# A change to a kernel

A Trainium2 kernel in raw Bass. Each change is traced through the code before it is run; then its result is given, and at the end why.

## The inputs

From the reference program:

~~~python
kernel_name = 'mk_lm_tower_d1_tok_ids768_r4_3e7bb3'
~~~

The reference program's inputs, by name, type and shape:

~~~text
x: int32 [64, 128]
fside_BSS_adj_cooc: float32 [64, 128, 128]
itok_BS_1_30519: int32 [64, 128]
fside_BSS_adj_het: float32 [64, 128, 128]
itok_BS_0_30521: int32 [64, 128]
fside_BSS_adj_isg: float32 [64, 128, 128]
itok_BS_1_30520: int32 [64, 128]
L0_tok_word_emb: float32 [30522, 192]
L0_tok_pos_emb: float32 [128, 192]
L0_tok_W_cooc: float32 [16, 192]
L0_tok_b_cooc: float32 [16]
L0_tok_W_het: float32 [16, 192]
L0_tok_b_het: float32 [16]
L0_tok_W_isg: float32 [16, 192]
L0_tok_b_isg: float32 [16]
L0_tok_W_proj: float32 [192, 240]
L0_tok_b_proj: float32 [192]
L0_tok_ln_gamma: float32 [192]
L0_tok_ln_beta: float32 [192]
L0_attn_w1: float32 [16, 3]
L0_attn_b1: float32 [16]
L0_attn_w2: float32 [16, 16]
L0_attn_b2: float32 [16]
L0_attn_w3: float32 [192, 16]
L0_attn_b3: float32 [192]
L0_attn_freq: float32 [16]
L0_attn_deltas_abs: float32 [192]
L0_attn_bias: float32 [192]
L0_ffn_Wr: float32 [8, 192]
L0_ffn_Wi: float32 [8, 768, 192]
L0_ffn_bi: float32 [8, 768]
L0_ffn_Wo: float32 [8, 192, 768]
L0_ffn_bo: float32 [8, 192]
~~~

## The kernel

This version passes the check below. Parts that the changes do not touch are left out, as marked.

~~~python
from contextlib import ExitStack
import concourse.bass as bass
from concourse import mybir
B, S, D = 64, 128, 192
V = 30522
GRAPHS, GD = 3, 16
E, F = 8, 768
D0 = 128
D1 = D - D0
PG = D1 + GRAPHS * GD
Q = 4
NQ = B // Q
FC = F // 128
WI, WO = 2 * F, FC * D
WE = WI + WO
UP, DOWN = WI + FC, WO + D
BLOB = UP + DOWN
XROW = 2 * D + 4
TS = 256
NT = (2 * B * S + E * (TS - 1)) // TS
NC = NT * TS // 128
CC = 8
NCH = D // CC
RING = 4
KG = GRAPHS * Q
QG = 4
GRP = QG * Q
NG = NQ // QG
XR = D // D1
HC = D // 2
PIECES = ((0, 8), (8, 24), (32, 32))
GROUPS = ((0, 32), (32, 32))
HALF = B // 2
W3 = 3
WB = 2
ROUNDS = -(-NT // WB)
AHEAD = 3
RX = 4
TG = 16
TB = B // TG
PICKS = 2 * TB
ID_0 = float((127 + 7 - B) * S)
NFFT = 2 * S
EPS_TOK, EPS_LN = 1e-12, 1e-5
TWO_PI = 6.283185307179586
C1 = 6.28125
C2 = 0.0019350051879882812
C3 = TWO_PI - C1 - C2
MAGIC = 12582912.0
SPARE = TS
def tower(nc, t, out):
    fp32, bf16, i32, u32 = mybir.dt.float32, mybir.dt.bfloat16, mybir.dt.int32, mybir.dt.uint32
    ALU, ACT, AX = mybir.AluOpType, mybir.ActivationFunctionType, mybir.AxisListType
    ctx = ExitStack()
    with ctx:
        def sb(name, shape, dt=fp32):
            return ctx.enter_context(nc.sbuf_tensor(name, shape, dt))
        def sem(name):
            return ctx.enter_context(nc.semaphore(name))
        def repeat(ap, at, n):
            dims = [list(d) for d in ap.ap]
            dims.insert(at, [0, n])
            return bass.AP(tensor=ap.tensor, offset=ap.offset, ap=dims)
        def reverse(ap):
            dims = [list(d) for d in ap.ap]
            step, n = dims[-1]
            dims[-1] = [-step, n]
            return bass.AP(tensor=ap.tensor, offset=ap.offset + step * (n - 1), ap=dims)
        def after(eng, semaphore, value):
            if not isinstance(value, int) or value > 0:
                eng.wait_ge(semaphore, value)
        def steps(eng, n, body, first=1, last=0):
            for it in range(first):
                body(it)
            with eng.Fori(first, n - last) as it:
                body(it)
            for it in range(n - last, n):
                body(it)
        out_rows = out[0:B * S, :].rearrange("(b s) d -> b s d", s=S)
        kpad_d = nc.dram_tensor("kpad_d", (D, NFFT), fp32).ap()
        xtab_d = nc.dram_tensor("xtab_d", (B * S, XROW // 2), fp32).ap()
        blob_d = nc.dram_tensor("blob_d", (E, 128, BLOB), fp32).ap()
        def parts(room):
            up_w, down_w = room[:, 0:UP], room[:, UP:BLOB]
            return (up_w[:, 0:WI // 2].bitcast(bf16), up_w[:, WI // 2:WI].bitcast(bf16), up_w[:, WI:UP],
                    down_w[:, 0:WO // 2].bitcast(bf16), down_w[:, WO // 2:WO].bitcast(bf16), down_w[:, WO:DOWN])
        ident = sb("ident", [128, 128])
        identb = sb("identb", [128, 128], bf16)
        tri = sb("tri", [128, 128], bf16)
        ones_b = sb("ones_b", [128, 128], bf16)
        zero_f = sb("zero_f", [128, 2, D])
        iota_f = sb("iota_f", [128, 256])
        iota_r = sb("iota_r", [128, NC, 2], bf16)
        cst = sb("cst", [128, 128 + 128 + 256 + 128 + 1 + NC + 2 * TG])
        powers = cst[:, 641 + NC:641 + NC + 2 * TG].rearrange("p (k g) -> p k g", k=2)
        mean_w = sb("mean_w", [128, Q])
        cs = sb("cs", [128, 2, KG])
        ids_i = sb("ids_i", [128, 1 + GRAPHS, B], i32)
        wp0 = sb("wp0", [128, D])
        wp1 = sb("wp1", [PG, D])
# ... lines 101 to 134 left out
        U = U_room[:, 0:D * B]
# ... lines 136 to 152 left out
        def carve(n):
            at[0] += n
            assert at[0] <= 2 * GRAPHS * Q * D
            return rt[:, at[0] - n:at[0]]
        oh = carve(2 * E * B).rearrange("p (k b e) -> p k b e", k=2, e=E)
        sl = carve(E * B).rearrange("p (b e) -> p b e", e=E)
        ohb = sb("ohb", [128, E * B], bf16)
        cum = sb("cum", [128, E * B], bf16)
        def of_group(room, g):
            first, n = GROUPS[g]
            return room[:, E * first:E * (first + n)].rearrange("p (e b) -> p e b", e=E)
        cnt = carve(4 * E).rearrange("p (a e) -> p a e", a=4)
        slot = carve(2 * B)
        sloti = carve(3 * 2 * B).bitcast(i32).rearrange("p (a k b) -> p a k b", a=3, k=2)
        slq = sb("slq", [128, TG, 2, TB], bf16)
        slp = sb("slp", [128, TG, 2, TB], bf16)
        cnti = sb("cnti", [128, 2, E], i32)
        row_k = sb("row_k", [128, NC])
        row_o = carve(NC)
        id_f = carve(NC)
        id_g = sb("id_g", [128, NC], i32)
        id_s = sb("id_s", [128, NC], i32)
        eidr = carve(1)
        eid = sb("eid", [1, NT], i32)
        tp = old_adj[:, 0:2 * CC * 128].rearrange("p (a c t) -> p a c t", a=2, c=CC)
        seg = wst[:, 1600:1600 + E * HALF].rearrange("p (e b) -> p e b", e=E)
        hot_p = wst[:, 0:1024].bitcast(bf16).rearrange("p (a m n i) -> p a m n i", a=2, m=PICKS // 2, i=2)
        hot_q = old_adj[:, 0:NC * PICKS].bitcast(bf16).rearrange("p (a m n i) -> p a m n i", a=2, m=PICKS // 2, i=2)
        hot_s = old_adj[:, NC * PICKS:2 * NC * PICKS].bitcast(bf16).rearrange("p (a m n i) -> p a m n i", a=2, m=PICKS // 2, i=2)
        def sums(i):
            return bank[5 + i // 2][:, (i % 2) * NC:(i % 2 + 1) * NC]
        wbuf = [U_room[:, w * BLOB:(w + 1) * BLOB] for w in range(WB)]
        flat = Hs[:, :, :].rearrange("p b d -> p (b d)")
        at_h = [0]
        def carve_h(n):
            at_h[0] += n
            assert at_h[0] <= D * B
            return flat[:, at_h[0] - n:at_h[0]]
        hf = [carve_h(FC * TS).rearrange("p (f n) -> p f n", f=FC) for _ in range(W3)]
        hh = [carve_h(FC * TS // 2).bitcast(bf16).rearrange("p (f n) -> p f n", f=FC) for _ in range(W3)]
        hl = [carve_h(FC * TS // 2).bitcast(bf16).rearrange("p (f n) -> p f n", f=FC) for _ in range(W3)]
        yo = carve_h(RX * 2 * D).rearrange("p (a h d) -> p a h d", a=RX, h=2)
        xg_f = blob[:, 0:RX * XROW].rearrange("p (a h x) -> p a h x", a=RX, h=2)
        xs = wst[:, 0:2 * 2 * D].bitcast(bf16).rearrange("p (a h x) -> p a h x", a=2, h=2)
        xgT = blob[:, RX * XROW:RX * XROW + W3 * 3 * TS // 2].bitcast(bf16).rearrange("p (a c n) -> p a c n", a=W3, c=3)
        wk = sb("wk", [128, W3, 2])
        bank = [ctx.enter_context(nc.psum_tensor(f"bank{i}", [128, 512], fp32)) for i in range(8)]
# ... lines 200 to 214 left out
        pool_turn = sem("pool_turn")
# ... lines 216 to 240 left out
        xrow_out = sem("xrow_out")
        h_out = sem("h_out")
        xn_t = sem("xn_t")
        var_ready = sem("var_ready")
# ... lines 245 to 262 left out
        table = sem("table")
        ids_done = sem("ids_done")
        wi_in = [sem(f"wi_in{w}") for w in range(WB)]
        wo_in = [sem(f"wo_in{w}") for w in range(WB)]
        xg_in = [sem(f"xg_in{x}") for x in range(RX)]
        x_hi = sem("x_hi")
        x_lo = sem("x_lo")
        xg_t = sem("xg_t")
        xgT_ready = sem("xgT_ready")
        up = sem("up")
        gelu = sem("gelu")
        hid = sem("hid")
        down = sem("down")
        biased = sem("biased")
        yo_ready = sem("yo_ready")
        scat = [sem(f"scat{h}") for h in range(2)]
        block = ctx.enter_context(nc.Block())
        N_LOADS = 17
        def store_expert(eng, e):
            eng.wait_ge(w_lo, e + 1)
            eng.dma_start(blob_d[bass.ds(e, 1), :, :].rearrange("e p x -> p (e x)"), blob[:, :]).then_inc(w_out, 16)
        @block.sync
        def _(sp):
            n = [0]
            def load(dst, src):
                n[0] += 1
                sp.dma_start(dst, src).then_inc(loaded, 16)
            sp.dma_start(ids_i[:, :, :], t["ids"].rearrange("p (j b) -> p j b", j=1 + GRAPHS)).then_inc(ids_in, 16)
            load(cst[:, :], t["cst"])
            load(wp0[:, :], t["WpT"][0:D0, :])
            load(wp1[:, :], t["WpT"][D0:D0 + PG, :])
            load(pos[:, :], t["pos"])
            load(bproj[:, :], t["b_proj"].partition_broadcast(128))
            load(scale_shift[:, :], t["gamma_beta"].partition_broadcast(128))
# ... lines 297 to 309 left out
            load(net[0:3, 19 + D:35 + D + S], t["net_in"])
            assert n[0] == N_LOADS, n[0]
            def load_adj(i, p):
                for j in range(GRAPHS):
                    sp.dma_start(adj_s[:, p, j, :, :].rearrange("p r h -> p (r h)"),
                                 t["adj"][j][bass.ds(i * Q, Q), :, :].rearrange("b (c r) h -> (b c) (r h)", r=Q)).then_inc(adj_in[p], 16)
            def load_expert(e):
                sp.dma_start(wst[:, :], t["wsrc"][bass.ds(e, 1), :, :].rearrange("e p x -> p (e x)")).then_inc(w_in, 16)
                bi, bo = parts(blob)[2], parts(blob)[5]
                sp.dma_start(bi, t["bi"][bass.ds(e, 1), :, :].rearrange("e p x -> p (e x)")).then_inc(w_in, 16)
                sp.dma_start(bo,
                              t["bo"][bass.ds(e, 1), :, :].rearrange("e o x -> o (e x)").to_broadcast([128, D])).then_inc(w_in, 16)
# ... lines 322 to 324 left out
            with sp.Fori(0, NQ // 2 - 1) as it:
# ... lines 326 to 328 left out
                sp.wait_ge(w_out, 16 * (it + 1))
                sp.sem_inc(sp_turn, 1)
                load_expert(it + 1)
            sp.wait_ge(kready, 2)
# ... lines 333 to 335 left out
            def load_toep(c, s):
                src = bass.AP(tensor=kpad_d.tensor, offset=c * (CC * NFFT), ap=[[1, 128], [NFFT, CC], [1, 128]])
                sp.dma_start(toep[:, s, :, :], src).then_inc(toep_in[s], 16)
# ... lines 339 to 342 left out
            with sp.Fori(1, NCH // RING) as it:
                for s in range(RING):
                    sp.wait_ge(turned, it * RING + s + 1 - RING)
                    load_toep(it * RING + s, s)
            def store_rows(g):
                sp.dma_start(out_rows[bass.ds(g * GRP, GRP), :, :].rearrange("b s d -> s b d"),
                             Hs[:, bass.ds(g * GRP, GRP), :]).then_inc(h_out, 16)
            def store_inputs(g):
                sp.wait_ge(wts_done, g // 2 + 1)
                sp.sem_inc(sp_turn, 1)
                sp.wait_ge(ln_done, QG * (g + 1))
                sp.sem_inc(sp_turn, 1)
                sp.dma_start(xtab_d[bass.ds(g * (GRP * S), GRP * S), :].rearrange("(b s) x -> s b x", s=S),
                             xrow_f[:, bass.ds(g * GRP, GRP), :]).then_inc(xrow_out, 16)
            sp.wait_ge(cast_done, 1)
            sp.dma_start(out[B * S:B * S + SPARE, :].rearrange("(a p) d -> p a d", a=2),
                         zero_f[:, :, :]).then_inc(h_out, 16)
            sp.wait_ge(conv_read, NCH)
            for g in range(NG):
                store_rows(g)
            for g in range(NG):
                store_inputs(g)
            sp.wait_ge(w_out, 16 * E)
            sp.wait_ge(xrow_out, 16 * NG)
            sp.wait_ge(eid_done, 1)
            def expert(q):
                return sp.value_load(eid[0:1, bass.ds(q, 1)], min_val=0, max_val=E - 1)
            def load_up(e, w):
                sp.dma_start(wbuf[w][:, 0:UP], blob_d[bass.ds(e, 1), :, 0:UP].rearrange("e p x -> p (e x)")).then_inc(wi_in[w], 16)
            def load_down(e, w):
                sp.dma_start(wbuf[w][:, UP:BLOB], blob_d[bass.ds(e, 1), :, UP:BLOB].rearrange("e p x -> p (e x)")).then_inc(wo_in[w], 16)
            for w in range(WB):
                load_up(expert(w), w)
                load_down(expert(w), w)
            def reload_up(q, w):
                e, held = expert(q), expert(q - WB)
                sp.wait_ge(gelu, FC // 2 * (q - WB + 1))
                sp.sem_inc(sp_turn, 1)
                with sp.If(e != held):
                    load_up(e, w)
                with sp.Else():
                    sp.sem_inc(wi_in[w], 16)
            def reload_down(q, w):
                e, held = expert(q), expert(q - WB)
                sp.wait_ge(biased, q - WB + 1)
                sp.sem_inc(sp_turn, 1)
                with sp.If(e != held):
                    load_down(e, w)
                with sp.Else():
                    sp.sem_inc(wo_in[w], 16)
            def reload(it):
                for w in range(WB):
                    q = WB * it + w
                    if isinstance(q, int) and q >= NT:
                        break
                    reload_up(q, w)
                    if not (isinstance(q, int) and q == WB):
                        reload_down(q - 1, 1 - w)
            reload(1)
            with sp.Fori(2, ROUNDS - 1) as it:
                reload(it)
            reload(ROUNDS - 1)
            reload_down(NT - 1, (NT - 1) % WB)
            sp.wait_ge(h_out, 16 * (NG + 1))
            for h in range(2):
                sp.wait_ge(scat[h], 16 * NT)
        @block.gpsimd
        def _(pool):
            def gathers(i):
                p = i % 2
                if i > 0:
                    pool.wait_ge(ev_in[1 - p][1], 16 * Q * ((i - 1) // 2 + 1))
                after(pool, emb_t, i - 1)
                for b in range(Q):
                    pool.indirect_dma_start(emb_g[:, p, b, :], None, t["word_emb"],
                                            bass.IndirectOffsetOnAxis(ap=ids_i[:, 0, i * Q + b:i * Q + b + 1], axis=0)).then_inc(emb_in[p], 16)
                after(pool, gvec, i - 1)
                for j in range(GRAPHS):
                    landed = emb_in[p] if j < 2 else ev_in[p][0]
                    if j > 0:
                        pool.wait_ge(landed, 16 * Q * (i // 2 + 1))
                    for b in range(Q):
                        pool.indirect_dma_start(ev_g[:, p, j, b, :], None, t["word_emb"],
                                                bass.IndirectOffsetOnAxis(ap=ids_i[:, 1 + j, i * Q + b:i * Q + b + 1], axis=0)).then_inc(ev_in[p][j], 16)
            pool.wait_ge(ids_in, 16)
            for i in range(NQ):
                gathers(i)
            for c in range(D0 // CC, NCH):
                k = c * CC - D0
                pool.wait_ge(conv_read, c + 1)
                nc.gpsimd.tensor_copy(rest_h[:, :, k:k + CC], Hs[:, :, c * CC:(c + 1) * CC]).then_inc(rest_done, 1)
            def fetch(q):
                after(pool, hid, q - RX + 1)
                for h in range(2):
                    pool.indirect_dma_start(xg_f[:, q % RX, h, :], None, xtab_d,
                                            bass.IndirectOffsetOnAxis(ap=id_g[:, 2 * q + h:2 * q + h + 1], axis=0)).then_inc(xg_in[q % RX], 16)
            def add_rows(q):
                for h in range(2):
                    after(pool, scat[h], 16 * q)
                pool.wait_ge(yo_ready, q + 1)
                for h in range(2):
                    pool.indirect_dma_start(out, bass.IndirectOffsetOnAxis(ap=id_s[:, 2 * q + h:2 * q + h + 1], axis=0), yo[:, q % RX, h, :], None,
                                            compute_op=ALU.add).then_inc(scat[h], 16)
            pool.wait_ge(xrow_out, 16 * NG)
            pool.wait_ge(w_out, 16 * E)
            pool.wait_ge(ids_done, 1)
            for q in range(AHEAD):
                fetch(q)
            pool.wait_ge(h_out, 16 * (NG + 1))
            for q in range(NT):
                if q + AHEAD < NT:
                    fetch(q + AHEAD)
                if q >= 2:
                    add_rows(q - 2)
            for q in range(NT - 2, NT):
                add_rows(q)
        @block.tensor
        def _(pe):
            mm = nc.tensor.matmul
            pe.wait_ge(loaded, 16 * N_LOADS)
            mm(bank[7][0:16, 0:128], w1T, net_z, start=True, stop=True).then_inc(filt_step, 1)
            nc.tensor.transpose(bank[1][:, 0:128], pos[:, 0:D0], cst[:, 0:128])
            nc.tensor.transpose(bank[1][0:D1, 128:256], pos[:, D0:D], cst[:, 0:128]).then_inc(pos_t, 1)
            pe.wait_ge(pos_ts, 1)
            mm(bank[2][:, 0:D], posT0[:, :], wp0[:, :], start=True, stop=False)
# ... lines 468 to 473 left out
            def filter_layer(n):
                pe.wait_ge(filt_in, n)
                if n == 1:
                    mm(bank[7][0:16, 128:256], w2T, sinb[:, 3, :], start=True, stop=True).then_inc(filt_step, 1)
                else:
                    mm(bank[7][:, 256:384], w3T[:, 0:D0], sinb[:, 4, :], start=True, stop=True)
                    mm(bank[7][0:D1, 384:512], w3T[:, D0:D], sinb[:, 4, :], start=True, stop=True).then_inc(filt_step, 1)
                    pe.wait_ge(kready, 2)
            def column_means(i, p):
                pe.wait_ge(summed, i + 1)
                after(pe, cs_ready, i)
                for j in range(GRAPHS):
                    k = p * KG + j * Q
                    last = mm(bank[0][:, k:k + Q], adj_s[:, p, j, 0, :], mean_w[:, :], start=True, stop=True)
                last.then_inc(colsum, 1)
            def turn_embeddings(it, i, p):
                after(pe, xt_ready, i)
                pe.wait_ge(emb_in[p], 16 * Q * (it + 1))
                for b in range(Q):
                    nc.tensor.transpose(bank[1][:, b * 128:(b + 1) * 128], emb_g[:, p, b, 0:D0], ident[:, :])
                    last = nc.tensor.transpose(bank[2][0:D1, b * 128:(b + 1) * 128], emb_g[:, p, b, D0:D], ident[:, :])
                last.then_inc(emb_t, 1)
            def graph_vectors(it, i, p):
                pe.wait_ge(cs_ready, i + 1)
                after(pe, gfeat_ready, i)
                for j in range(GRAPHS):
                    pe.wait_ge(ev_in[p][j], 16 * Q * (it + 1))
                    for b in range(Q):
                        k = j * Q + b
                        mm(bank[3][:, k:k + 1], ev_g[:, p, j, b, 0:D0], cs[:, p, k:k + 1], start=True, stop=True)
                        last = mm(bank[3][:, 16 + k:17 + k], ev_g[:, p, j, b, D - 128:D], cs[:, p, k:k + 1], start=True, stop=True)
                last.then_inc(gvec, 1)
            def graph_features(i):
                pe.wait_ge(gt_ready, i + 1)
                for j in range(GRAPHS):
                    for c in range(2):
                        last = mm(bank[3][:, 256:256 + Q], wg[:, c, j, :], gt_s[:, c, j * Q:(j + 1) * Q],
                                  start=j == 0 and c == 0, stop=j == GRAPHS - 1 and c == 1)
                last.then_inc(gfeat, 1)
            def project(i, p):
                after(pe, proj_read, i - 1)
                pe.wait_ge(gfeat_ready, i + 1)
                for b in range(Q):
                    ps = bank[4 + 2 * p + b // 2][:, (b % 2) * D:(b % 2 + 1) * D]
                    mm(ps, xt0[:, p, b * 128:(b + 1) * 128], wp0[:, :], start=True, stop=False)
                    last = mm(ps, xt1[0:PG, p, b * 128:(b + 1) * 128], wp1[:, :], start=False, stop=True)
                last.then_inc(proj, 1)
# ... lines 521 to 537 left out
            def chunk(it, s):
                c = it * RING + s
                pe.wait_ge(turned, c + 1)
                for k in range(CC):
                    n = 2 if k < CC - 1 else 1
                    last = mm(bank[6 + s % 2][:, k * B:(k + n) * B], tp[:, s % 2, k, :],
                              Ut[:, bass.ds(c * CC + k, n), :].rearrange("p c b -> p (c b)"), start=True, stop=True)
                last.then_inc(conv, 1)
# ... lines 546 to 566 left out
            def score(i):
                p = i % 2
                g = next(k for k, (first, n) in enumerate(GROUPS) if i * Q < first + n)
                pe.wait_ge(xnT_ready, i + 1)
                after(pe, chosen, g - 1)
                for h in range(Q // 2):
                    at_h = (i * Q - GROUPS[g][0] + 2 * h) * E
                    for r in range(XR):
                        last = mm(bank[3 + g % 2][:, at_h:at_h + 128], xnT[:, p, XR * h + r, :], wr[:, r, :], start=r == 0, stop=r == XR - 1)
                last.then_inc(logits, 1)
            def rank(g):
                pe.wait_ge(hot_ready, g + 1)
                first, n = GROUPS[g]
                place = bank[7][:, E * first:E * (first + n)]
                by_row = lambda ap: ap.rearrange("p e b -> p b e")
                mm(place, tri[:, :], by_row(of_group(ohb, g)), start=True, stop=False)
                last = mm(place, ones_b[:, :], by_row(of_group(cum, g)), start=False, stop=g == 0)
                for k in range(g):
                    ends = of_group(cum, k)[:, :, GROUPS[k][1] - 1]
                    last = mm(place, ones_b[:, :], repeat(ends, 1, n), start=False, stop=k == g - 1)
                last = mm(bank[0][:, 0:E], ones_b[:, :], of_group(cum, g)[:, :, n - 1], start=g == 0, stop=g == len(GROUPS) - 1)
                last.then_inc(ranks, 1)
# ... lines 589 to 613 left out
            def turn_rows(q):
                pe.wait_ge(x_lo, q + 1)
                for h in range(2):
                    for c in range(3):
                        last = nc.tensor.transpose(xT_ps[:, c * TS + h * 128:c * TS + h * 128 + 128],
                                                   xs[:, q % 2, h, c * 128:(c + 1) * 128], identb[:, :])
                last.then_inc(xg_t, 1)
# ... lines 621 to 663 left out
        def _(act):
# ... lines 665 to 668 left out
            def filter_sine(n):
                act.wait_ge(filt_arg, n + 1)
                f(sinb[:, 3 + n, :], sinb[:, 2, :], ACT.Sin).then_inc(filt_in, 1)
            def filter_decay():
                trow = cst[:, 512:640]
                f(dec[:, 0, :], trow, ACT.Exp, scale=filt[:, 0, 3:4])
                f(dec[0:D1, 1, :], trow[0:D1, :], ACT.Exp, scale=filt[0:D1, 1, 3:4]).then_inc(dec_done, 1)
# ... lines 676 to 678 left out
            def column_copy(i, p):
                act.wait_ge(colsum, i + 1)
                after(act, gvec, i - 1)
                f(cs[:, p, :], bank[0][:, p * KG:(p + 1) * KG], ACT.Copy).then_inc(cs_ready, 1)
            def embedding_copy(i, p):
                act.wait_ge(emb_t, i + 1)
                after(act, proj, i - 1)
                f(xt0[:, p, :], bank[1][:, :], ACT.Copy)
                f(xt1[0:D1, p, :], bank[2][0:D1, :], ACT.Copy).then_inc(xt_ready, 1)
            def graphs(i, p):
                act.wait_ge(gvec, i + 1)
                f(gt_s[:, 0, :], bank[3][:, 0:KG], ACT.Copy)
                f(gt_s[:, 1, :], bank[3][:, 16:16 + KG], ACT.Copy).then_inc(gt_ready, 1)
                act.wait_ge(gfeat, i + 1)
                f(xt1[D1:PG, p, :].rearrange("p (b s) -> p b s", b=Q), repeat(bank[3][D1:PG, 256:256 + Q], 2, 128), ACT.Relu,
                  bias=gbias[D1:PG, :]).then_inc(gfeat_ready, 1)
            def normal(i, p):
                act.wait_ge(ln_ready, i + 1)
                for b in range(Q):
                    last = f(Ut[:, :, bass.ds(i * Q + b, 1)].rearrange("p c b -> p (c b)"),
                             Hs[:, bass.ds(i * Q + b, 1), :].rearrange("p b d -> p (b d)"), ACT.Identity,
                             scale=ln2[:, p, 0, b:b + 1], bias=ln2[:, p, 1, b:b + 1])
                last.then_inc(rows_done, 1)
            def split_hi(e):
                act.wait_ge(w_in, 48 * (e + 1))
                f(parts(blob)[0], wst[:, 0:WI], ACT.Copy)
                f(parts(blob)[3], wst[:, WI:WE], ACT.Copy).then_inc(w_hi, 1)
# ... lines 706 to 723 left out
            def turn(it, s):
                act.wait_ge(toep_in[s], 16 * (it + 1))
                after(act, conv, it * RING + s - 1)
                f(tp[:, s % 2, :, :], reverse(toep[:, s, :, :]), ACT.Copy).then_inc(turned, 1)
# ... lines 728 to 735 left out
            def seeds(k):
                first, n = PIECES[k]
                b = slice(first, first + n)
                act.wait_ge(var_ready, k + 1)
                f(seed[:, 1, b], seed[:, 0, b], ACT.Sqrt, scale=-2.0).then_inc(seed_ready, 1)
            def turned_for(b):
                return max(0, min(NQ, -(-((b + 1) * XROW // 2 - 72 * B) // (Q * D1))))
            def row_part(b):
                if b % Q == 0:
                    act.wait_ge(moments_done, next(k for k, (first, n) in enumerate(PIECES) if b < first + n) + 1)
                last = f(xrow_f[:, b, 0:D], Hs[:, b, :], ACT.Identity, scale=ln3[:, 0, b:b + 1], bias=ln3[:, 1, b:b + 1])
                if b % Q == Q - 1:
                    last.then_inc(ln_done, 1)
            def turned_parts(i):
                p = i % 2
                src = (bank[1], bank[2]) if p == 0 else (bank[5], bank[6])
                act.wait_ge(xn_t, i + 1)
                after(act, logits, i - 1)
                f(xnT[:, p, 0:4, :], src[0][:, :].rearrange("p (c n) -> p c n", c=4), ACT.Copy)
                f(xnT[:, p, 4:6, :], src[1][:, 0:256].rearrange("p (c n) -> p c n", c=2), ACT.Copy).then_inc(xnT_ready, 1)
            def gap_exp(h):
                act.wait_ge(gap_ready, h + 1)
                b = slice(h * HALF, (h + 1) * HALF)
                f(wsm[:, 1, b], wsm[:, 0, b], ACT.Exp).then_inc(exp_done, 1)
# ... lines 760 to 783 left out
            def row_hi(q):
                act.wait_ge(xg_in[q % RX], 32 * (q // RX + 1))
                after(act, xg_t, q - 1)
                f(xs[:, q % 2, :, 0:D], xg_f[:, q % RX, :, 0:D], ACT.Copy).then_inc(x_hi, 1)
            row_hi(0)
            act.wait_ge(h_out, 16 * (NG + 1))
            def hidden(q, w):
                bi = parts(wbuf[q % WB])[2]
                for c in range(0, FC, 2):
                    act.wait_ge(up, FC // 2 * q + c // 2 + 1)
                    for d in (c, c + 1):
                        ps = bank[2 + c // 2][:, (d % 2) * TS:(d % 2 + 1) * TS]
                        f(hh[w][:, d, :], ps, ACT.Gelu, bias=bi[:, d:d + 1])
                        last = f(hf[w][:, d, :], ps, ACT.Gelu, bias=bi[:, d:d + 1])
                    last.then_inc(gelu, 1)
# ... lines 799 to 804 left out
        def _(dve):
# ... lines 806 to 832 left out
            v.tensor_scalar(filt[:, 0, 3:4], filt[:, 0, 0:1], -1.0, None, ALU.mult)
            v.tensor_scalar(filt[0:D1, 1, 3:4], filt[0:D1, 1, 0:1], -1.0, None, ALU.mult).then_inc(cast_done, 1)
            def filter_argument(n):
                dve.wait_ge(filt_step, n + 1)
# ... lines 837 to 851 left out
            def filter_taps():
                dve.wait_ge(filt_step, 3)
                dve.wait_ge(dec_done, 1)
                for c, n in ((0, D0), (1, D1)):
                    kk = kT[0:n, c, 0:S]
                    v.tensor_scalar(kk, bank[7][0:n, 256 + 128 * c:384 + 128 * c], filt[0:n, c, 1:2], 1.0 / NFFT, ALU.add, ALU.mult)
                    fence()
                    v.tensor_tensor(kk, kk, dec[0:n, c, :], ALU.mult)
                    fence()
                    v.tensor_tensor(kT[0:n, c, S - 1:S], kT[0:n, c, S - 1:S], filt[0:n, c, 2:3], ALU.add).then_inc(kready, 1)
# ... lines 862 to 886 left out
            def aggregate(n):
                fence()
                for b in range(n):
                    v.bn_aggr(mv[:, b, :], stats[:, b, :])
                fence()
            def moments(n, src):
                for b in range(n):
                    v.bn_stats(stats[:, b, :], src(b))
                aggregate(n)
# ... lines 896 to 916 left out
            def split_lo(e):
                dve.wait_ge(w_hi, e + 1)
                hi_up, lo_up, _, hi_down, lo_down, _ = parts(blob)
                v.tensor_tensor(lo_up, wst[:, 0:WI], hi_up, ALU.subtract)
                v.tensor_tensor(lo_down, wst[:, WI:WE], hi_down, ALU.subtract).then_inc(w_lo, 1)
            def row_sums(i, p, turn):
                dve.wait_ge(adj_in[p], 16 * GRAPHS * turn)
                a = adj_s[:, p, :, :, :]
                v.tensor_tensor(a[:, :, 0:2, :], a[:, :, 0:2, :], a[:, :, 2:4, :], ALU.add)
                fence()
                v.tensor_tensor(a[:, :, 0, :], a[:, :, 0, :], a[:, :, 1, :], ALU.add).then_inc(summed, 1)
# ... lines 928 to 930 left out
            def pairs(it):
                if not (isinstance(it, int) and it == NQ // 2 - 1):
                    row_sums(2 * it + 2, 0, it + 2)
                rows(2 * it, 0)
                if isinstance(it, int) and it == 0:
                    filter_argument(1)
                    filter_taps()
                if not (isinstance(it, int) and it > 0):
                    split_lo(it)
                if not (isinstance(it, int) and it == NQ // 2 - 1):
                    row_sums(2 * it + 3, 1, it + 2)
                rows(2 * it + 1, 1)
# ... lines 943 to 948 left out
            def add_conv(it, s):
                c = it * RING + s
                dve.wait_ge(conv, c + 1)
                h = Hs[:, :, bass.ds(c * CC, CC)]
                v.tensor_tensor(h, h, bank[6 + s % 2][:, :].rearrange("p (c b) -> p b c", b=B), ALU.add).then_inc(conv_read, 1)
            fence()
            def block_stats(r, places):
                for b in places:
                    v.bn_stats(hstats[:, b, r, :], Hs[:, b:b + 1, r * D1:(r + 1) * D1].rearrange("p b d -> p (b d)"))
# ... lines 958 to 970 left out
            def variances(k):
                first, n = PIECES[k]
                block_stats(2, range(first, first + n))
                fence()
                for b in range(first, first + n):
                    v.bn_aggr(hmv[:, b, :], hstats[:, b, :, :])
                fence()
                b = slice(first, first + n)
                v.tensor_scalar(seed[:, 0, b], hmv[:, b, 1], EPS_LN, -0.5, ALU.add, ALU.mult).then_inc(var_ready, 1)
# ... lines 980 to 993 left out
            def choices(g):
# ... lines 995 to 1000 left out
                for k in range(2):
                    v.tensor_reduce(best[:, k, 0:n], src, AX.X, ALU.max)
                    fence()
                    v.tensor_tensor(pick[:, 0, 0:n, :], src, repeat(best[:, k, 0:n], 2, E), ALU.is_equal)
                    fence()
                    v.tensor_tensor(pick[:, 0, 0:n, :], pick[:, 0, 0:n, :], rev, ALU.mult)
                    fence()
                    v.tensor_reduce(best[:, 2 + k, 0:n], pick[:, 0, 0:n, :], AX.X, ALU.max)
                    fence()
                    v.tensor_tensor(oh[:, k, b, :], rev, repeat(best[:, 2 + k, 0:n], 2, E), ALU.is_equal)
                    fence()
                    if k == 0:
# ... lines 1013 to 1016 left out
            def hot_sum(g):
                first, n = GROUPS[g]
                b = slice(first, first + n)
                flat_e = lambda ap: ap.rearrange("p e b -> p (e b)")
                v.tensor_tensor(of_group(ohb, g).rearrange("p e b -> p b e"), oh[:, 0, b, :], oh[:, 1, b, :], ALU.add)
                fence()
                v.tensor_tensor_scan(flat_e(of_group(cum, g)), flat_e(seg), flat_e(of_group(ohb, g)), 0.0,
                                     ALU.mult, ALU.add).then_inc(hot_ready, 1)
            def gaps(h):
                b = slice(h * HALF, (h + 1) * HALF)
                v.tensor_tensor(wsm[:, 0, b], wsm[:, 0, b], ln3[:, 0, b], ALU.mult).then_inc(gap_ready, 1)
            def shares(h):
                b = slice(h * HALF, (h + 1) * HALF)
                dve.wait_ge(exp_done, h + 1)
                v.tensor_scalar(wsm[:, 2, b], wsm[:, 1, b], 1.0, None, ALU.add)
                fence()
                v.reciprocal(wsm[:, 3, b], wsm[:, 2, b])
                fence()
                v.tensor_copy(xrow_f[:, b, D], wsm[:, 3, b])
                v.scalar_tensor_tensor(xrow_f[:, b, D + 1], wsm[:, 1, b], 1.0, wsm[:, 3, b], ALU.subtract, ALU.mult).then_inc(wts_done, 1)
# ... lines 1037 to 1050 left out
            dve.wait_ge(ranks, len(GROUPS))
            v.tensor_scalar(cnti[:, 0, :], bank[0][:, 0:E], float(TS - 1), None, ALU.add)
            fence()
            v.tensor_scalar(cnti[:, 1, :], cnti[:, 0, :], 8, None, ALU.logical_shift_right)
            fence()
            v.tensor_copy(cnt[:, 1, :], cnti[:, 1, :])
# ... lines 1057 to 1059 left out
            v.tensor_tensor(cnt[:, 3, :], cnt[:, 2, :], cnt[:, 1, :], ALU.subtract)
            v.tensor_scalar(cnt[:, 0, :], cnt[:, 2, :], cst[:, 640:641], None, ALU.is_le)
            fence()
            v.tensor_reduce(eidr, cnt[:, 0, :], AX.X, ALU.add).then_inc(experts_at, 1)
            v.scalar_tensor_tensor(sl, repeat(cnt[:, 3, :], 1, B), float(TS), bank[7][:, :].rearrange("p (b e) -> p b e", e=E), ALU.mult, ALU.add)
            fence()
            v.tensor_tensor(oh, oh, repeat(sl, 1, 2), ALU.mult)
            fence()
            v.tensor_reduce(slot, oh.rearrange("p k b e -> p (k b) e"), AX.X, ALU.add)
            fence()
            v.tensor_copy(sloti[:, 0, :, :].rearrange("p k b -> p (k b)"), slot)
            fence()
            v.tensor_scalar(sloti[:, 1, :, :], sloti[:, 0, :, :], 7, None, ALU.logical_shift_right)
            v.tensor_scalar(sloti[:, 2, :, :], sloti[:, 0, :, :], 127, None, ALU.bitwise_and)
            fence()
            for a, places in ((1, slq), (2, slp)):
                v.tensor_copy(places[:, :, :, :], sloti[:, a, :, :].rearrange("p k (t g) -> p g k t", g=TG))
            fence()
            def one_hot(out, places, g, width):
                here = places[:, g, :, :].rearrange("p k (m i) -> p (k m) i", i=2)
                return v.tensor_tensor(out, repeat(iota_r[:, 0:width, :], 1, PICKS // 2), repeat(here, 2, width), ALU.is_equal)
            for g in range(TG):
                after(dve, hot_s_ready, g - 1)
                one_hot(hot_q[:, g % 2, :, :, :], slq, g, NC).then_inc(hot_q_ready, 1)
                after(dve, pick_used, g - 1)
                one_hot(hot_p[:, g % 2, :, :, :], slp, g, 128).then_inc(hot_p_ready, 1)
                if g == 1:
                    dve.wait_ge(eid_turned, 1)
                    v.tensor_scalar(eid[:, :], bank[1][0:1, 0:NT], float(E - 1), None, ALU.min).then_inc(eid_done, 1)
            dve.wait_ge(table, 1)
            v.tensor_scalar(id_f, sums(0), 2.0 ** -B, None, ALU.mult)
            for i in range(1, TB):
                fence()
                v.scalar_tensor_tensor(id_f, sums(i), 2.0 ** (TG * i - B), id_f, ALU.mult, ALU.add)
            fence()
            v.tensor_scalar(id_s[:, :], id_f.bitcast(i32), 16, None, ALU.logical_shift_right)
            fence()
            v.tensor_copy(id_f, id_s[:, :])
            fence()
            v.tensor_scalar(row_o, id_f, 0.5, None, ALU.is_lt)
            v.tensor_scalar(row_k[:, :], id_f, ID_0 + B * S - 0.5, None, ALU.is_gt)
            fence()
            v.tensor_scalar(id_f, id_f, ID_0, 0.0, ALU.subtract, ALU.max)
            v.tensor_tensor(row_o, row_o, cst[:, 641:641 + NC], ALU.mult)
            fence()
            v.scalar_tensor_tensor(id_f, row_k[:, :], -float(B * S), id_f, ALU.mult, ALU.add)
            fence()
            v.tensor_copy(id_g[:, :], id_f)
            v.tensor_tensor(id_s[:, :], id_f, row_o, ALU.add)
            fence()
            dve.sem_inc(ids_done, 1)
            def row_lo(q):
                dve.wait_ge(x_hi, q + 1)
                rows, split = xg_f[:, q % RX, :, :], xs[:, q % 2, :, :]
                v.tensor_tensor(split[:, :, D:D + D1], rows[:, :, D0:D], split[:, :, D0:D], ALU.subtract)
                v.tensor_tensor(split[:, :, D + D1:2 * D], rows[:, :, 0:D0], split[:, :, 0:D0], ALU.subtract).then_inc(x_lo, 1)
            def transposed(q, w):
                dve.wait_ge(xg_t, q + 1)
                v.tensor_copy(xgT[:, w, :, :], bank[0][:, :].bitcast(bf16)[:, 0:3 * TS].rearrange("p (c n) -> p c n", c=3)).then_inc(xgT_ready, 1)
            def weights(q, w):
                for h in range(2):
                    v.scalar_tensor_tensor(wk[:, w, h:h + 1], xg_f[:, q % RX, h, D + 1:D + 2], row_k[:, 2 * q + h:2 * q + h + 1],
                                           xg_f[:, q % RX, h, D:D + 1], ALU.mult, ALU.add)
            def split_hidden(q, w, blocks):
                for c in blocks:
                    dve.wait_ge(gelu, FC // 2 * q + c // 2 + 1)
                    last = v.tensor_tensor(hl[w][:, c:c + 2, :], hf[w][:, c:c + 2, :], hh[w][:, c:c + 2, :], ALU.subtract)
                return last
            def bias_out(q):
                w, x = q % W3, q % RX
                for h in range(2):
                    after(dve, scat[h], 16 * (q - RX + 1))
                dve.wait_ge(down, q + 1)
                v.tensor_tensor(yo[:, x, :, :], bank[5 + w][:, 0:2 * D].rearrange("p (h d) -> p h d", h=2),
                                repeat(parts(wbuf[q % WB])[5], 1, 2), ALU.add).then_inc(biased, 1)
                fence()
                for h in range(2):
                    last = v.tensor_scalar(yo[:, x, h, :], yo[:, x, h, :], wk[:, w, h:h + 1], None, ALU.mult)
                last.then_inc(yo_ready, 1)
            row_lo(0)
            transposed(0, 0)
            dve.wait_ge(h_out, 16 * (NG + 1))
            for q in range(NT):
                weights(q, q % W3)
                if q + 1 < NT:
                    row_lo(q + 1)
                after(dve, down, q - W3 + 1)
                if q == 0:
                    transposed(1, 1)
                split_hidden(q, q % W3, (0, 2))
                if 0 < q < NT - 1:
                    transposed(q + 1, (q + 1) % W3)
                split_hidden(q, q % W3, (4,)).then_inc(hid, 1)
                if q > 0:
                    bias_out(q - 1)
            bias_out(NT - 1)
def kernel(**inputs):
    import numpy as np
    import concourse.bacc as bacc
    from concourse.bass_utils import run_bass_kernel_spmd
    a = {k: np.asarray(x) for k, x in inputs.items()}
    L = "L0_tok_"
    t = np.linspace(0.0, 1.0, S).astype(np.float32)
    w = 2.0 * np.pi * np.linspace(0.0, float(S - 1), S) / S
    zT = np.stack([t, np.cos(1e-4 * w), -np.sin(1e-4 * w)]).astype(np.float32)[:, ::-1]
    r = np.arange(128, dtype=np.float32)
    cst = np.concatenate([np.eye(128, dtype=np.float32), (r[:, None] < r[None, :]).astype(np.float32),
                          np.tile(np.arange(256, dtype=np.float32), (128, 1)), np.tile(t[::-1], (128, 1)), r[:, None],
                          (B * S + r[:, None] + 128 * (np.arange(NC) % 2)[None, :]).astype(np.float32),
                          np.ldexp(np.float32(128) + r[:, None], np.concatenate([np.arange(TG) + B * k for k in range(2)])[None, :])
                          .astype(np.float32)], axis=1)
    Wi, Wo = a["L0_ffn_Wi"], a["L0_ffn_Wo"]
    wiT = Wi.transpose(0, 2, 1)
    rest = wiT[:, D0:, :]
    wsrc = np.concatenate([wiT[:, :D0, :], np.concatenate([rest, rest], axis=1),
                           Wo.transpose(0, 2, 1).reshape(E, FC, 128, D).transpose(0, 2, 1, 3).reshape(E, 128, FC * D)], axis=2)
    ids = np.stack([a["x"], a["itok_BS_1_30519"], a["itok_BS_0_30521"], a["itok_BS_1_30520"]])
    col = lambda x: x[:, None]
    arrays = {
        "ids": ids.transpose(2, 0, 1).reshape(S, -1),
        "cst": cst,
        "adj0": a["fside_BSS_adj_cooc"], "adj1": a["fside_BSS_adj_het"], "adj2": a["fside_BSS_adj_isg"],
        "word_emb": a[L + "word_emb"], "pos": a[L + "pos_emb"], "WpT": a[L + "W_proj"].T,
        "b_proj": a[L + "b_proj"], "gamma_beta": np.concatenate([a[L + "ln_gamma"], a[L + "ln_beta"]]),
        "WgT": np.concatenate([a[L + "W_cooc"].T, a[L + "W_het"].T, a[L + "W_isg"].T], axis=1),
        "gbias": col(np.concatenate([a[L + "b_cooc"], a[L + "b_het"], a[L + "b_isg"]])),
        "WrT": a["L0_ffn_Wr"].T,
        "filt": np.stack([a["L0_attn_deltas_abs"], a["L0_attn_b3"], a["L0_attn_bias"]], axis=1),
        "net": np.concatenate([a["L0_attn_w2"].T, a["L0_attn_w3"].T,
                               np.stack([a["L0_attn_b1"], a["L0_attn_b2"], a["L0_attn_freq"]], axis=1)], axis=1),
        "net_in": np.concatenate([a["L0_attn_w1"].T, zT], axis=1),
        "wsrc": wsrc, "bi": a["L0_ffn_bi"].reshape(E, FC, 128).transpose(0, 2, 1), "bo": a["L0_ffn_bo"][:, None, :],
    }
    nc = bacc.Bacc("TRN2", target_bir_lowering=False, num_devices=1)
    feeds, handles = {}, {}
    for name, x in arrays.items():
        feeds[f"in_{name}"] = np.ascontiguousarray(x)
        handles[name] = nc.dram_tensor(f"in_{name}", x.shape, mybir.dt.from_np(x.dtype), kind="ExternalInput").ap()
    handles["adj"] = [handles[f"adj{j}"] for j in range(GRAPHS)]
    out = nc.dram_tensor("out_0", (B * S + SPARE, D), mybir.dt.float32, kind="ExternalOutput").ap()
    tower(nc, handles, out)
    res = run_bass_kernel_spmd(nc, [feeds], core_ids=[0])
    return res.results[0]["out_0"][0:B * S].reshape(B, S, D)
~~~

## The check

Each version is built for the chip and then run in the instruction-level simulator with its race detector on. The run must end, and the outputs must be finite and agree with the reference within bounds. A version can fail by a data race, a semaphore race, a deadlock, NaN or inf, wrong values, a read of memory that it has not written, or a refusal by the build. The simulator fills memory that was never written with NaN and refuses most reads of bytes that still belong to an earlier tile.

## Change 1, to the kernel above

~~~diff
--- before.py
+++ after.py
@@ -47,7 +47,8 @@
 C2 = 0.0019350051879882812
 C3 = TWO_PI - C1 - C2
 MAGIC = 12582912.0
-SPARE = TS
+SPARE = 2 * TS
+LATE = 8
 def tower(nc, t, out):
     fp32, bf16, i32, u32 = mybir.dt.float32, mybir.dt.bfloat16, mybir.dt.int32, mybir.dt.uint32
     ALU, ACT, AX = mybir.AluOpType, mybir.ActivationFunctionType, mybir.AxisListType
@@ -174,6 +175,8 @@
         id_s = sb("id_s", [128, NC], i32)
         eidr = carve(1)
         eid = sb("eid", [1, NT], i32)
+        marks = sb("marks", [1, 3, LATE])
+        late = sb("late", [1, LATE], i32)
         tp = old_adj[:, 0:2 * CC * 128].rearrange("p (a c t) -> p a c t", a=2, c=CC)
         seg = wst[:, 1600:1600 + E * HALF].rearrange("p (e b) -> p e b", e=E)
         hot_p = wst[:, 0:1024].bitcast(bf16).rearrange("p (a m n i) -> p a m n i", a=2, m=PICKS // 2, i=2)
@@ -275,9 +278,11 @@
         down = sem("down")
         biased = sem("biased")
         yo_ready = sem("yo_ready")
-        scat = [sem(f"scat{h}") for h in range(2)]
+        scat = [[sem(f"scat{h}{a}") for a in range(2)] for h in range(2)]
         block = ctx.enter_context(nc.Block())
         N_LOADS = 17
+        def landed_by(q):
+            return 16 * (q // 2 + 1)
         def store_expert(eng, e):
             eng.wait_ge(w_lo, e + 1)
             eng.dma_start(blob_d[bass.ds(e, 1), :, :].rearrange("e p x -> p (e x)"), blob[:, :]).then_inc(w_out, 16)
@@ -355,8 +360,8 @@
                 sp.dma_start(xtab_d[bass.ds(g * (GRP * S), GRP * S), :].rearrange("(b s) x -> s b x", s=S),
                              xrow_f[:, bass.ds(g * GRP, GRP), :]).then_inc(xrow_out, 16)
             sp.wait_ge(cast_done, 1)
-            sp.dma_start(out[B * S:B * S + SPARE, :].rearrange("(a p) d -> p a d", a=2),
-                         zero_f[:, :, :]).then_inc(h_out, 16)
+            sp.dma_start(out[B * S:B * S + SPARE, :].rearrange("(a p) d -> p a d", p=128),
+                         repeat(zero_f[:, 0, :], 1, SPARE // 128)).then_inc(h_out, 16)
             sp.wait_ge(conv_read, NCH)
             for g in range(NG):
                 store_rows(g)
@@ -405,7 +410,8 @@
             reload_down(NT - 1, (NT - 1) % WB)
             sp.wait_ge(h_out, 16 * (NG + 1))
             for h in range(2):
-                sp.wait_ge(scat[h], 16 * NT)
+                for a in range(2):
+                    sp.wait_ge(scat[h][a], landed_by(NT - 1 - (NT - 1 - a) % 2))
         @block.gpsimd
         def _(pool):
             def gathers(i):
@@ -437,17 +443,23 @@
                     pool.indirect_dma_start(xg_f[:, q % RX, h, :], None, xtab_d,
                                             bass.IndirectOffsetOnAxis(ap=id_g[:, 2 * q + h:2 * q + h + 1], axis=0)).then_inc(xg_in[q % RX], 16)
             def add_rows(q):
+                before = held[q] if q in held else landed_by(q - 1)
                 for h in range(2):
-                    after(pool, scat[h], 16 * q)
+                    if q > 1:
+                        pool.wait_ge(scat[h][q % 2], landed_by(q - 2))
+                    if q > 0:
+                        pool.wait_ge(scat[h][(q - 1) % 2], before)
+                        pool.sem_inc(pool_turn, 1)
                 pool.wait_ge(yo_ready, q + 1)
                 for h in range(2):
                     pool.indirect_dma_start(out, bass.IndirectOffsetOnAxis(ap=id_s[:, 2 * q + h:2 * q + h + 1], axis=0), yo[:, q % RX, h, :], None,
-                                            compute_op=ALU.add).then_inc(scat[h], 16)
+                                            compute_op=ALU.add).then_inc(scat[h][q % 2], 16)
             pool.wait_ge(xrow_out, 16 * NG)
             pool.wait_ge(w_out, 16 * E)
             pool.wait_ge(ids_done, 1)
             for q in range(AHEAD):
                 fetch(q)
+            held = {NT - LATE + k: pool.value_load(late[0:1, k:k + 1], min_val=landed_by(NT - LATE - 3), max_val=landed_by(NT - 2)) for k in range(LATE)}
             pool.wait_ge(h_out, 16 * (NG + 1))
             for q in range(NT):
                 if q + AHEAD < NT:
@@ -1086,6 +1098,18 @@
                 if g == 1:
                     dve.wait_ge(eid_turned, 1)
                     v.tensor_scalar(eid[:, :], bank[1][0:1, 0:NT], float(E - 1), None, ALU.min).then_inc(eid_done, 1)
+            raw = bank[1][0:1, :]
+            assert (NT - LATE) % 2 == 1
+            v.tensor_copy(marks[:, 0, :], raw[:, NT - LATE:NT])
+            fence()
+            v.tensor_tensor(marks[:, 1, :], raw[:, NT - LATE - 1:NT - 1], marks[:, 0, :], ALU.not_equal)
+            fence()
+            v.scalar_tensor_tensor(marks[:, 2, :], marks[:, 0, :], E - 0.5, marks[:, 1, :], ALU.is_lt, ALU.mult)
+            fence()
+            v.tensor_tensor(marks[:, 1, :].rearrange("o (k i) -> o k i", i=2), marks[:, 2, :].rearrange("o (k i) -> o k i", i=2),
+                            repeat(cst[0:1, 256:256 + LATE // 2], 2, 2), ALU.add)
+            fence()
+            v.tensor_scalar(late[:, :], marks[:, 1, :], 16.0, float(landed_by(NT - LATE - 3)), ALU.mult, ALU.add)
             dve.wait_ge(table, 1)
             v.tensor_scalar(id_f, sums(0), 2.0 ** -B, None, ALU.mult)
             for i in range(1, TB):
@@ -1128,7 +1152,8 @@
             def bias_out(q):
                 w, x = q % W3, q % RX
                 for h in range(2):
-                    after(dve, scat[h], 16 * (q - RX + 1))
+                    if q >= RX:
+                        dve.wait_ge(scat[h][q % 2], landed_by(q - RX))
                 dve.wait_ge(down, q + 1)
                 v.tensor_tensor(yo[:, x, :, :], bank[5 + w][:, 0:2 * D].rearrange("p (h d) -> p h d", h=2),
                                 repeat(parts(wbuf[q % WB])[5], 1, 2), ALU.add).then_inc(biased, 1)
@@ -1165,7 +1190,7 @@
     r = np.arange(128, dtype=np.float32)
     cst = np.concatenate([np.eye(128, dtype=np.float32), (r[:, None] < r[None, :]).astype(np.float32),
                           np.tile(np.arange(256, dtype=np.float32), (128, 1)), np.tile(t[::-1], (128, 1)), r[:, None],
-                          (B * S + r[:, None] + 128 * (np.arange(NC) % 2)[None, :]).astype(np.float32),
+                          (B * S + r[:, None] + 128 * (np.arange(NC) % (SPARE // 128))[None, :]).astype(np.float32),
                           np.ldexp(np.float32(128) + r[:, None], np.concatenate([np.arange(TG) + B * k for k in range(2)])[None, :])
                           .astype(np.float32)], axis=1)
     Wi, Wo = a["L0_ffn_Wi"], a["L0_ffn_Wo"]
~~~

### Trace

1. The diff, hunk by hunk.
 - `SPARE` goes from 256 to 512, and `LATE = 8` is new.
 - New SBUF tensors are `marks` [1,3,8] fp32 and `late` [1,8] i32.
 - `scat` becomes `scat[h][a]`, four semaphores instead of two, and `landed_by(q) = 16*(q//2+1)` is new.
 - The zeroing DMA now covers 512 spare rows, with a step-0 source over `zero_f[:, 0, :]`.
 - The final SP waits use the four semaphores.
 - `add_rows` waits by parity, with `held[q]` for the last tiles and a `pool_turn` increment.
 - `held` is eight `value_load`s from `late`.
 - DVE computes `late` from `bank[1]` row 0.
 - `bias_out` waits by parity.
 - The host's spare row table uses `np.arange(NC) % 4`.

2. Constants. NT = (16384 + 2040)//256 = 71 and NC = 142. NT-LATE = 63 is odd, so `assert (NT - LATE) % 2 == 1` holds. `cst` keeps its width of 128+128+256+128+1+142+32. Columns 256:260 are the start of the 0..255 iota, so on row 0 they read 0,1,2,3.

3. Spare rows. `out` has B*S+512 rows, because `kernel` uses SPARE too. `rearrange("(a p) d -> p a d", p=128)` gives [128,4,192]. The source `repeat(zero_f[:, 0, :], 1, 4)` gives [128],[0,4],[1,192], the same shape. Only the source repeats, and the Trainium skill's DMA page allows that. The largest spare id is 8192+127+384 = 8703, the last row. The h_out count is still NG+1 DMAs. Does any pad slot land outside the zeroed rows? Column 2q+h takes block (2q+h)%4: blocks 0,1 for even tiles and 2,3 for odd tiles, all of them zeroed.

4. Semaphore counts by hand. Tile 0 adds 16 to scat[h][0], tile 1 to scat[h][1], tile 2 brings scat[h][0] to 32. Tile 2 first waits `scat[h][0] >= landed_by(0)` = 16. Tile 3 waits scat[h][1] >= landed_by(1) = 16, then scat[h][0] >= landed_by(2) = 32. Tile 63 waits scat[h][1] >= landed_by(61) = 496. Tile 70 waits scat[h][0] >= landed_by(68) = 560. So at most one DMA per semaphore is in flight, and no increment of a later DMA can fill an earlier one's count. At q = 0 there is no wait, and at q = 1 only scat[h][0] >= 16. No stall arises, since every awaited tile was issued earlier in pool order.

5. End waits. For a=0, NT-1-(70)%2 = 70, so landed_by is 576; tiles 0,2..70 are 36 DMAs, 576. For a=1, 70-(69%2) = 69, so 560; 35 odd tiles, 560. Both are exact.

6. `bias_out(q)`, q >= 4: wait scat[h][q%2] >= landed_by(q-4). Slot q%4 was last read by tile q-4, which has the same parity. At q=4 that is 16, tile 0 landed. At q=70 it is landed_by(66) = 544, 34 even tiles, 0..66. The old `16*(q-3)` meant the same tile. The reuse of `yo` stays ordered. The DVE wait needs tile q-4 issued, and pool issues that on yo_ready of q-4, already given.

7. The value of `held`. For q=63+k, the same-expert case needs nothing past landed_by(q-3), and the differing case needs landed_by(q-1), 16 higher. `late` = 16*(m + k//2) + landed_by(60) = 16*(m + k//2) + 496.
 - k=0, q=63: m=1 gives 512 = landed_by(62), and m=0 gives 496.
 - k=1, q=64: m=1 gives 512 = landed_by(63).
 - k=2, q=65: m=0 gives 512 = landed_by(62), and m=1 gives 528 = landed_by(64).
 - k=7, q=70: m=1 gives 496+64 = 560 = landed_by(69).
 The bounds given to `value_load` are 496 and landed_by(69) = 560, so every value is inside.

8. Is it safe for tile q to run beside tile q-1 when m=0? m = (raw[q] < 7.5) * (raw[q-1] != raw[q]). `eidr` counts ends `is_le` the tile index, so raw is the expert, or 8 past the last used tile. Same expert: a token occupies one slot per expert, so real rows are disjoint. Pad rows differ by step 3. raw[q] = 8: tile q holds pads only, in the other parity's blocks. Differing real experts may share a token (top two), and then m=1 forces the full wait. Tile q against q-2 is always waited on. Hence two accumulates in flight never touch one row. Could a detector object to the wide `out` operand itself? The two h scatters of one tile already run together with disjoint rows in the version that passes, so the new pairs are of the same kind.

9. `bank[1]` contents. `eid` is taken from `bank[1][0:1, 0:NT]` after `eid_turned`, and the new reads take columns 62:71, inside that range. Could TensorE overwrite them or collide? Printed users of that stage are sums in banks 5 and 6, up outputs in 2 to 4, down outputs in 5 to 7, and the row transposes read through `bank[0]`. `turned_parts` sources in bank 1 precede the ranks. Part of the TensorE code after `rank` is left out; nothing printed puts a later write in bank 1.

10. Operand legality. `tensor_tensor(marks[1], raw, marks[0], not_equal)` has one PSUM input and one SBUF input, as the skill's PSUM page requires. All operands start at partition 0. The step-0 `cst` view is [1,4,2], matching `marks` with i=2. Rows of `marks` are rewritten only after a `fence()`. `late` gets exact multiples of 16 as i32.

11. Publishing `late`. The last write has no fence directly after it, which invites a stale read by pool. But DVE later runs several `fence()` calls, the last right before `dve.sem_inc(ids_done, 1)`, and pool waits `ids_done` before `held` is built. `fence` takes no operand, its body is not printed, and it serves the same purpose for `id_s`, whose write likewise precedes it. The chain covers `late`.

12. Pool registers and increments. Eight loaded values stay live while the unrolled loop runs; bacc allocates registers, and the skill gives no limit that eight would break. A register wait value is the same kind as those in `Fori` bodies. `pool_turn` gains 140 increments after waits. No printed wait reads it, though lines around its declaration are left out. Does anything still use `scat[h]` as one semaphore? SP, pool and DVE uses are all changed.

13. Space grows by 128 bytes of data per partition and two semaphores. The total cannot be formed from what is printed.

14. Weighing. Counts, parities, pad rows and bounds all agree at first, middle and last tiles. The riskiest new access is tile q's accumulate beside tile q-1's in `out`. `marks[:, 2, :]` with `ALU.not_equal` and `E - 0.5` closes it, together with `np.arange(NC) % (SPARE // 128)`. What remains is unseen TensorE writes to bank 1 and register allocation on pool. The forecast is a pass.

Verdict before the run: it passes the check (chance of passing: 82 in 100).

### Result

The version passed the check. It also gave the right result on a Trainium2 chip.

## Why change 1 passed

A near version deadlocked:

~~~text
DeadlockException: Deadlock detected!
simulate(): machine quiescent with 5 timeline(s) still parked — deadlock:
  The program has branches, so an instruction said to be still to come may never run.
  Core 0: SP is stuck at I-636 (EventSemaphore): scat01 (Sem194) is 560 and must be >= 576. Everything found on this core that adds to it has run; PL I-2966 (DMACopy, kernel.py:455) is the last in program order.
  Core 0: PL is stuck at I-14546 (EventSemaphore, just after kernel.py:455): barrier_Pool_Activation_PE_DVE_SP_gather (Sem96) is 3 and must be >= 4. SP I-14543 (Drain) would add 1, but comes 2 instructions after I-636, where SP is stuck.
[cut]
~~~

From that version to this one:

~~~diff
--- before.py
+++ after.py
@@ -412,5 +412,5 @@
             for h in range(2):
                 for a in range(2):
-                    sp.wait_ge(scat[h][a], landed_by(NT - 2 + a))
+                    sp.wait_ge(scat[h][a], landed_by(NT - 1 - (NT - 1 - a) % 2))
         @block.gpsimd
         def _(pool):
~~~

The change splits each scatter semaphore by tile parity, so no final wait of SP may be above what its own parity adds. With NT = 71, even tiles 0 to 70 are 36 DMAs, 576, and odd tiles 1 to 69 are 35 DMAs, 560. `landed_by(NT - 1 - (NT - 1 - a) % 2)` picks tile 70 for a = 0 and tile 69 for a = 1: 576 and 560.

The near version wrote `landed_by(NT - 2 + a)`: 560 for a = 0 and 576 for a = 1, exchanged. Its message shows it: scat01 "is 560 and must be >= 576", and everything found that adds to it has run. SP never reaches its Drain, so Pool waits at the barrier. Its a = 0 wait of 560 would also have left tile 70 out of SP's own wait. The rule comes from the code and the message: a wait above the sum of all increments never ends.

The other risk is the late overlap of tile q with tile q-1. `ALU.not_equal` and `E - 0.5` allow it only for one expert or for a tile with pads alone, and `np.arange(NC) % (SPARE // 128)` gives neighbouring tiles different spare rows. The DMA page says that an accumulate reads its destination and writes it later, and that another write to the same bytes landing in between is lost; here the rows are disjoint.

The trace in hindsight. The forecast was right. Step 5 decided it, by counting 36 even and 35 odd tiles against 576 and 560, which is what the near version got wrong. Steps 7 and 8 closed the overlap of late tiles. Step 9 rested partly on left-out TensorE code for bank 1, step 11 on the unprinted body of `fence`, and step 12 on register allocation and on unprinted lines about `pool_turn`. The build and the simulator pass settle those for the check. The chip run gave the right result too, though one right run does not prove every timing.

To carry over. When one completion semaphore is split by parity, recount the final waits for each half from the actual number of tiles, above all when that number is odd, and check that each equals the sum of its own increments.
